# A change to a kernel

A Trainium2 kernel in raw Bass. Each change is traced through the code before it is run; then its result is given, and at the end why.

## The inputs

From the reference program:

~~~python
kernel_name = 'mk_recurrent_d1_jaxref_r8_b58ba0'
_drawn_inputs = setup_inputs
def setup_inputs(seed: int=0):
    np.random.seed(seed)
    _w = jnp.asarray
    def _L0_attn_setup():
        import jax, jax.numpy as jnp
        import numpy as np
        EMBED_DIM = 256
        NUM_HEADS = 32
        HEAD_DIM = EMBED_DIM // NUM_HEADS
        BATCH = 2
        SEQ_LEN = 256
        key = jax.random.key(seed)
        ks = jax.random.split(key, 5)
        scale = 1.0 / np.sqrt(EMBED_DIM)
        x = jax.random.normal(ks[0], (BATCH, SEQ_LEN, EMBED_DIM), dtype=jnp.float32)
        Wq = jax.random.normal(ks[1], (EMBED_DIM, EMBED_DIM), dtype=jnp.float32) * scale
        Wk = jax.random.normal(ks[2], (EMBED_DIM, EMBED_DIM), dtype=jnp.float32) * scale
        Wv = jax.random.normal(ks[3], (EMBED_DIM, EMBED_DIM), dtype=jnp.float32) * scale
        Wo = jax.random.normal(ks[4], (EMBED_DIM, EMBED_DIM), dtype=jnp.float32) * scale
        return {'x': x, 'Wq': Wq, 'Wk': Wk, 'Wv': Wv, 'Wo': Wo}
    _L0_attn_in = _L0_attn_setup()
    def _L0_ffn_setup():
        import jax, jax.numpy as jnp
        import numpy as np
        N_GROUP = 8
        TOPK_GROUP = 3
        TOP_K = 6
        ROUTED_SCALE = 1.0
        key = jax.random.key(seed)
        ks = jax.random.split(key, 8)
        B, S, H, I, E = (2, 256, 256, 128, 32)
        SI = 2 * I
        s = 0.02
        return {'hidden_states': jax.random.normal(ks[0], (B, S, H), jnp.float32), 'gate_weight': jax.random.normal(ks[1], (E, H), jnp.float32) * s, 'w1': jax.random.normal(ks[2], (E, I, H), jnp.float32) * s, 'w2': jax.random.normal(ks[3], (E, H, I), jnp.float32) * s, 'w3': jax.random.normal(ks[4], (E, I, H), jnp.float32) * s, 'sw1': jax.random.normal(ks[5], (SI, H), jnp.float32) * s, 'sw2': jax.random.normal(ks[6], (H, SI), jnp.float32) * s, 'sw3': jax.random.normal(ks[7], (SI, H), jnp.float32) * s}
    _L0_ffn_in = _L0_ffn_setup()
    _d = {'L0_attn_x': _L0_attn_in['x'], 'L0_attn_Wq': _L0_attn_in['Wq'], 'L0_attn_Wk': _L0_attn_in['Wk'], 'L0_attn_Wv': _L0_attn_in['Wv'], 'L0_attn_Wo': _L0_attn_in['Wo'], 'L0_ffn_gate_weight': _L0_ffn_in['gate_weight'], 'L0_ffn_w1': _L0_ffn_in['w1'], 'L0_ffn_w2': _L0_ffn_in['w2'], 'L0_ffn_w3': _L0_ffn_in['w3'], 'L0_ffn_sw1': _L0_ffn_in['sw1'], 'L0_ffn_sw2': _L0_ffn_in['sw2'], 'L0_ffn_sw3': _L0_ffn_in['sw3']}
    _x0 = _d['L0_attn_x']
    _d['L0_attn_x'] = jax.random.normal(jax.random.fold_in(jax.random.key(seed), 1), (8, 512, 256), dtype=_x0.dtype)
    del _x0
    return _d
def setup_inputs(seed=0):
    import zlib
    import numpy as np
    out = dict(_drawn_inputs(seed))
    spreads = {}
    factors = {'L0_attn_Wq': 7.196,
     'L0_attn_Wk': 7.267,
     'L0_attn_Wv': 7.167,
     'L0_attn_Wo': 7.189,
     'L0_ffn_gate_weight': 8.0,
     'L0_ffn_w1': 8.0,
     'L0_ffn_w2': 8.0,
     'L0_ffn_w3': 8.0,
     'L0_ffn_sw1': 7.606,
     'L0_ffn_sw2': 7.551,
     'L0_ffn_sw3': 7.53}
    for name, (base, spread) in spreads.items():
        noise = np.random.default_rng([zlib.crc32(name.encode()), seed]).standard_normal(out[name].shape)
        drawn = base * np.exp(spread * noise) if base else spread * noise
        out[name] = jnp.asarray(drawn.astype(out[name].dtype))
    for name, factor in factors.items():
        out[name] = (out[name] * factor).astype(out[name].dtype)
    return out
~~~

## The kernel

This version passes the check below. Parts that the changes do not touch are left out, as marked.

~~~python
from contextlib import ExitStack
import numpy as np
import concourse.bass as bass
from concourse import mybir
ALU = mybir.AluOpType
ACT = mybir.ActivationFunctionType
F32 = mybir.dt.float32
BF16 = mybir.dt.bfloat16
F16 = mybir.dt.float16
I32 = mybir.dt.int32
AX_X = mybir.AxisListType.X
P = 128
B, S, H = 8, 512, 256
T = B * S
TILES = T // P
TB = S // P
HC = H // P
E, I, SI = 32, 128, 256
GROUPS, TOP_GROUPS, TOP_K = 8, 3, 6
PER_GROUP = E // GROUPS
# ... lines 21 to 32 stand in the diff
X_UP, W_UP = 256.0, 64.0
PARTS = ((0, 0), (0, 1), (1, 0))
SLOT_RING = 8
ACCS = 2
class Item:
    def __init__(self, base, c, unroll):
        self.base, self.c, self.unroll = base, c, unroll
        self.n = base + c
        self.static = isinstance(base, int)
        self.slot = c % unroll
    def rounds(self, each, back=0):
        return self.base * (each // self.unroll) + each * ((self.c - back) // self.unroll)
    def behind(self, k):
        return not self.static or self.n >= k
def settle(eng, waited, item):
    if not item.static:
        eng.sem_inc(waited, 1)
def rolled(eng, total, unroll, peel, body):
    for c in range(peel):
        body(Item(0, c, unroll))
    if peel < total:
        with eng.Fori(peel // unroll, total // unroll) as r:
            for c in range(unroll):
                body(Item(r * unroll, c, unroll))
def registers(nc, engine, table, at, n, most):
# ... lines 58 to 64 stand in the diff
        for stage, lead in stages:
            if isinstance(base, int) and not 0 <= c + lead < total:
                continue
            item = Item(base, c + lead, unroll)
            if numbers:
                item.number = loaded[c + lead - least] if loaded else lambda n=item.n: numbers(n, 1)[0]
            stage(item)
    loop_to = (total - most) // unroll * unroll
    for s in range(-most, loop_from):
        step(0, s)
    with eng.Fori(loop_from // unroll, loop_to // unroll) as r:
        loaded = [lambda v=v: v for v in numbers(r * unroll + least, unroll + most - least)] if numbers else None
        for c in range(unroll):
            step(r * unroll, c, loaded)
    for s in range(loop_to, total - least):
        step(0, s)
def gated_attention_moe(nc, x, wq, wk, wvT, wo, gwT, wexp, sw13T, sw2T, out):
    with ExitStack() as ctx:
        def sb(name, shape, dt=F32):
            return ctx.enter_context(nc.sbuf_tensor(name, shape, dt))
        def sem(name):
            return ctx.enter_context(nc.semaphore(name))
# ... lines 87 to 90 left out
        acc_d = [nc.dram_tensor(f"acc{k}_d", [T + P, H], F32).ap() for k in range(ACCS)]
# ... lines 92 to 95 left out
        s_all = sb("s_all", [P, TILES * H])
# ... lines 97 to 102 left out
        def chunks(v, c=HC):
            return v.rearrange("p (c n) -> p c n", c=c)
        disp, xn, xnT = zip(*[(chunks(carve(TB * ROW), TB), chunks(carve(TB * H), TB), chunks(carve(HC * S)))
                              for _ in range(2)])
        raw_last = early[:, 0:EB * WEXP]
# ... lines 108 to 111 left out
        pad = sb("pad", [P, ROW])
        ident = sb("ident", [P, P])
        tri = sb("tri", [P, P], BF16)
        ones = sb("ones", [P, P], BF16)
        work = sb("work", [P, 9 * 512 + 2 * 1024])
        def part(at, n, c=None):
            return chunks(work[:, at:at + n], c) if c else work[:, at:at + n]
        g_s, a_s, p_s, r_s, m_s = (part(512 * k, 512, HC) for k in range(5))
        silu_s = [part(2560 + 512 * k, 512) for k in range(2)]
        hT_s = part(3584, 1024, HC)
# ... lines 122 to 132 stand in the diff
        gs, ggt, geq, gpref, gsel = (carve(gfull) for _ in range(5))
        expd = shifted
        cnt_et, inc_et, pos, wts = gt, eq, pref, scores
        sel16 = sb("sel16", [P, full], BF16)
        restart = sb("restart", [P, full])
# ... lines 138 to 153 left out
        w_off, w_col, w_row = tables
# ... lines 155 to 157 left out
        def last(k):
            return w_all[:, k * TB * H:(k + 1) * TB * H]
        accs_l = [[last((ACCS + 2) * k + n) for k in range(LAST_RING)] for n in range(ACCS)]
        g_l, o_l = ([last((ACCS + 2) * k + ACCS + n) for k in range(LAST_RING)] for n in range(2))
        ps = ctx.enter_context(nc.psum_tensor("ps", [P, 8, 512], F32))
        s_waited_dve, s_waited_pool, s_waited_sp = (sem(f"s_waited_{e}") for e in ("dve", "pool", "sp"))
        s_const = sem("s_const")
# ... lines 165 to 170 stand in the diff
        s_stats = sem("s_stats")
        s_ln = sem("s_ln")
        s_var = sem("s_var")
        s_std = sem("s_std")
# ... lines 175 to 183 left out
        s_sel = sem("s_sel")
        s_cnt = sem("s_cnt")
        s_pos = sem("s_pos")
# ... lines 187 to 192 left out
        s_g_ps, s_a_ps, s_s_ps, s_r_ps, s_m_ps = (sem(f"s_{n}_ps") for n in "gasrm")
        s_g, s_a, s_p, s_r, s_m = (sem(f"s_{n}") for n in "gaprm")
        s_ab_ps = sem("s_ab_ps")
        s_silu = sem("s_silu")
# ... lines 197 to 199 left out
        s_at_ps = sem("s_at_ps")
        s_at = sem("s_at")
# ... lines 202 to 206 left out
        s_zero = sem("s_zero")
# ... lines 208 to 210 left out
        s_ehThi, s_ehT, s_ey = (sem(n) for n in ("s_ehThi", "s_ehT", "s_ey"))
        s_add = sems("s_add", SLOT_RING)
# ... lines 213 to 215 left out
        s_out = sems("s_out", LAST_RING)
        def weights_of(b, low):
            return w16[:, bass.ds(b.n * (EB * 2 * WEXP), EB * 2 * WEXP)].rearrange(
                "p (e c) -> p e c", e=EB)[:, :, low * WEXP:(low + 1) * WEXP]
        def raw_weights(b, last):
            v = raw_last if last else w_all[:, bass.ds((b.n + 1) * (EB * WEXP), EB * WEXP)]
            return v.rearrange("p (e c) -> p e c", e=EB)
        block = ctx.enter_context(nc.Block())
        ENG = mybir.EngineType
        @block.sync
        def _(sp):
            for b in range(B):
                sp.dma_start(s_all[:, b * TB * H:(b + 1) * TB * H].rearrange("p (t c) -> p t c", c=H),
                             x_b[b]).then_inc(s_x[b], 16)
            def rows(b):
                sp.wait_ge(s_xn, b.n * TB + TB)
                settle(sp, s_waited_sp, b)
                if b.behind(2):
                    sp.wait_ge(s_disp[b.slot], b.rounds(16 * TB * TOP_K))
                sp.dma_start(disp[b.slot][:, :, 0:H], xn[b.slot]).then_inc(s_rows[b.slot], 16)
# ... lines 236 to 242 stand in the diff
                    sp.dma_start(table_d[k].rearrange("(c p) -> p c", p=P), table[:, k, :]).then_inc(s_table_d, 16)
            sp.wait_ge(s_table_d, 48)
            for k in range(3):
                sp.dma_start(tables[k][:, 1:1 + 2 * P], table_d[k:k + 1, :]).then_inc(s_tables, 16)
            sp.wait_ge(s_tables, 48)
            for k in range(2):
                sp.wait_ge(s_disp[k], 16 * TOP_K * TILES // 2)
            sp.wait_ge(s_pads, 32)
            sp.wait_ge(s_at, 2 * B)
            for k in range(2):
                sp.wait_ge(s_acc0[k], 16 * (B // 2))
            def load_slots(t, row):
                if t.behind(SLOT_RING):
                    sp.wait_ge(s_add[t.slot], t.rounds(16))
                sp.dma_start(slot[:, t.slot, :], slots_d[bass.ds(row, P), :]).then_inc(s_slot[t.slot], 16)
            def round_of_slots(base):
                for c, row in enumerate(registers(nc, ENG.SP, w_row, base, SLOT_RING, SLOTS - P)):
                    load_slots(Item(base, c, SLOT_RING), row)
            round_of_slots(0)
            sp.wait_ge(s_wlo, B)
            sp.dma_start(x_last.rearrange("p (b t c) -> p b t c", t=TB, c=H),
                         x.rearrange("(b t p) c -> p b t c", t=TB, p=P)).then_inc(s_xl, 16)
            with sp.Fori(1, SLOT_TILES // SLOT_RING) as r:
                round_of_slots(r * SLOT_RING)
            for k in range(SLOT_RING):
                sp.wait_ge(s_add[k], 16 * (SLOT_TILES // SLOT_RING))
            def load_last(b):
                for dst, src in zip(accs_l, acc_b):
                    sp.dma_start(dst[b.slot].rearrange("p (t c) -> p t c", c=H), src[b.n]).then_inc(s_fin[b.slot], 16)
            def store_out(b):
                sp.wait_ge(s_o, b.n + 1)
                sp.dma_start(out_b[b.n], o_l[b.slot].rearrange("p (t c) -> p t c", c=H)).then_inc(s_out[b.slot], 16)
            for c in range(LAST_RING):
                load_last(Item(0, c, LAST_RING))
            for c in range(B - LAST_RING):
                sp.wait_ge(s_gate, c + 1)
# ... lines 279 to 282 left out
            for k in range(LAST_RING):
                sp.wait_ge(s_out[k], 16 * (B // LAST_RING))
        @block.gpsimd
        def _(pool):
            pool.memset(ident[:], 0.0).then_inc(s_const, 1)
            pool.memset(pad[:], 0.0).then_inc(s_const, 1)
            pool.memset(tri[:], 1.0).then_inc(s_const, 1)
            pool.memset(ones[:], 1.0).then_inc(s_const, 1)
# ... lines 291 to 298 left out
            pool.affine_select(out=ident[:], in_=ident[:], compare_op=ALU.not_equal, fill=1.0,
                               base=0, pattern=[[-1, P]], channel_multiplier=1).then_inc(s_const, 1)
            pool.iota(pad[:, C_TOKEN:C_TOKEN + 1].bitcast(I32), pattern=[[0, 1]], base=T, channel_multiplier=1).then_inc(s_const, 1)
            pool.affine_select(out=tri[:], in_=tri[:], compare_op=ALU.is_gt, fill=0.0,
                               base=0, pattern=[[1, P]], channel_multiplier=-1).then_inc(s_const, 1)
            for r, n in ((restart, E), (restart4, TB), (restart8, GROUPS)):
                pool.memset(r[:].rearrange("p (t e) -> p t e", e=n)[:, :, 0:1], 0.0).then_inc(s_const, 1)
            def scatter_rows(b):
                pool.wait_ge(s_rows[b.slot], b.rounds(16) + 16)
                pool.wait_ge(s_extra, b.n + 1)
                settle(pool, s_waited_pool, b)
                for t in range(TB):
                    for k in range(TOP_K):
                        at = disp[b.slot][:, t, C_SLOT + k:C_SLOT + k + 1].bitcast(I32)
                        pool.indirect_dma_start(slots_d[:, :], bass.IndirectOffsetOnAxis(ap=at, axis=0),
                                                disp[b.slot][:, t, :], None, bounds_check=SLOTS - 1,
                                                oob_is_err=False).then_inc(s_disp[b.slot], 16)
            rolled(pool, B, 2, 0, scatter_rows)
            pool.wait_ge(s_zero, 16 * ACCS)
            def add_rows(t):
                if t.behind(ACCS):
                    pool.wait_ge(s_add[(t.slot - ACCS) % SLOT_RING], t.rounds(16, back=ACCS) + 16)
                pool.wait_ge(s_ey, t.n + 1)
# ... lines 322 to 328 stand in the diff
                pool.wait_ge(s_gate, b.n + 1)
                pool.tensor_tensor(g_l[b.slot], g_l[b.slot], s_all[:, bass.ds(b.n * (TB * H), TB * H)],
                                   ALU.mult).then_inc(s_sg, 1)
            rolled(pool, B, LAST_RING, 0, gate)
        @block.scalar
        def _(act):
# ... lines 335 to 338 left out
            def root(b):
                act.wait_ge(s_var, b.n + 1)
                act.activation(std[:], var[:], ACT.Sqrt).then_inc(s_std, 1)
            def turned(b):
                for n in range(2):
# ... lines 344 to 370 stand in the diff
                    act.wait_ge(s_y_ps, b.n * 2 + n + 1)
                    act.activation(y_s[b.slot][:, 2 * n:2 * n + 2, :],
                                   ps[:, 6 + n, :].rearrange("p (t c) -> p t c", c=H), ACT.Copy).then_inc(s_y, 1)
                act.wait_ge(s_r_ps, b.n + 1)
# ... lines 375 to 404 stand in the diff
                    act.wait_ge(s_eab_ps, t.n - 1)
                act.wait_ge(s_eT_ps, t.n + 1)
                act.activation(xT[t.slot % 2][:, 0], chunks(ps[:, t.slot % 2, 0:H]), ACT.Copy, scale=X_UP).then_inc(s_eThi, 1)
            def silu(t):
                if t.behind(2):
                    act.wait_ge(s_eh, t.n - 1)
                act.wait_ge(s_eab_ps, t.n + 1)
                act.activation(silu_e[t.slot % 2], ps[:, 2 + t.slot % 2, 0:I], ACT.Silu,
                               scale=1.0 / (X_UP * W_UP)).then_inc(s_esilu, 1)
            def turned_hidden(t):
                act.wait_ge(s_ehT_ps, t.n + 1)
                if t.behind(2):
                    act.wait_ge(s_ey_ps, t.n - 1)
# ... lines 418 to 427 stand in the diff
            def gate(b):
                act.wait_ge(s_sum, b.n * (ACCS - 1) + ACCS - 1)
                if b.behind(LAST_RING):
                    act.wait_ge(s_o, b.n - LAST_RING + 1)
                act.activation(g_l[b.slot], accs_l[0][b.slot], ACT.Silu).then_inc(s_gate, 1)
            rolled(act, B, LAST_RING, LAST_RING, gate)
        @block.tensor
        def _(pe):
            pe.wait_ge(s_const, 18)
            pe.wait_ge(s_gw, 16)
# ... lines 438 to 445 stand in the diff
                                              xn[b.slot][:, 2 * n + t, c * P:(c + 1) * P], ident[:])
                    mm.then_inc(s_xt_ps, 1)
                if b.behind(1):
                    pe.wait_ge(s_h, b.n * HC - 1)
                for t in range(TB):
                    if t % 2 == 0:
                        pe.wait_ge(s_xt, b.n * 2 + t // 2 + 1)
                    for c in range(HC):
# ... lines 454 to 459 stand in the diff
                        mm = pe.matmul(ps[:, bank, m * H:(m + 1) * H], lhs[:, k, m * P:(m + 1) * P], rhs[:, k, :],
                                       start=(k == 0), stop=(k == HC - 1))
                mm.then_inc(done, 1)
            def shared_up(b, m):
# ... lines 464 to 467 left out
                mm.then_inc(s_ab_ps, 1)
            def by_tile(b, bank, lhs, rhs, done):
                for n in range(2):
                    for t in range(2):
                        for k in range(HC):
                            at = (2 * n + t) * P
# ... lines 474 to 476 left out
            def batch(b, more=True):
                xb = xn[b.slot]
                if b.behind(1):
                    pe.wait_ge(s_m, b.n)
                for m in range(HC):
                    for t in range(TB):
                        mm = pe.matmul(ps[:, 0, m * H:(m + 1) * H], xb[:, t, m * P:(m + 1) * P], xb[:, t, :],
# ... lines 484 to 499 stand in the diff
                pe.wait_ge(s_a, b.n + 1)
                product(0, w_q, a_s, s_s_ps)
                if more:
                    turn(Item(b.base, b.c + 1, 2))
                pe.wait_ge(s_h, b.n * HC + HC)
                by_tile(b, 6, hT_s, sw2, s_y_ps)
                pe.wait_ge(s_p, b.n * HC + HC)
# ... lines 507 to 519 stand in the diff
            with pe.Fori(1, (B - 2) // 2) as r:
                for c in range(2):
                    batch(Item(r * 2, c, 2))
            batch(Item(0, B - 2, 2))
            batch(Item(0, B - 1, 2), more=False)
            pe.wait_ge(s_tables, 48)
            pe.wait_ge(s_wlo, B)
            pe.wait_ge(s_at, 2 * B)
            pe.wait_ge(s_y, 2 * B)
            def turn_rows(t):
                pe.wait_ge(s_slot[t.slot], t.rounds(16) + 16)
# ... lines 531 to 563 left out
        def _(dve):
            LN_STEPS = 8
            LINKS = 36
            def normal(b, var_done=None):
                base = b.n * LN_STEPS
                xb = s_all[:, bass.ds(b.n * (TB * H), TB * H)]
                for t in range(TB):
                    dve.bn_stats(stats[:, t, :], s_all[:, bass.ds(b.n * (TB * H) + t * H, H)]).then_inc(s_stats, 1)
                dve.wait_ge(s_stats, b.n * TB + TB)
                settle(dve, s_waited_dve, b)
                for t in range(TB):
                    ins = dve.bn_aggr(mv[:, t, :], stats[:, t, :])
                ins.then_inc(s_ln, 1)
                dve.wait_ge(s_ln, base + 1)
                dve.tensor_scalar(var[:], mv[:, :, 1], EPS, None, ALU.add).then_inc(s_var, 1)
            def normal_end(b):
                base = b.n * LN_STEPS
                dve.wait_ge(s_std, b.n + 1)
                dve.reciprocal(rough[:], std[:]).then_inc(s_ln, 1)
                dve.wait_ge(s_ln, base + 2)
                dve.tensor_tensor(newt[:], rough[:], rough[:], ALU.mult).then_inc(s_ln, 1)
                dve.wait_ge(s_ln, base + 3)
                dve.tensor_tensor(newt[:], newt[:], var[:], ALU.mult).then_inc(s_ln, 1)
                dve.wait_ge(s_ln, base + 4)
                dve.tensor_scalar(newt[:], newt[:], -0.5, 1.5, ALU.mult, ALU.add).then_inc(s_ln, 1)
                dve.wait_ge(s_ln, base + 5)
                dve.tensor_tensor(rstd[:], rough[:], newt[:], ALU.mult).then_inc(s_ln, 3)
                dve.wait_ge(s_ln, base + LN_STEPS)
                if b.behind(2):
                    dve.wait_ge(s_rows[b.slot], b.rounds(16))
                    dve.wait_ge(s_g_ps, b.n - 1)
                for t in range(TB):
                    dve.tensor_scalar(xn[b.slot][:, t, :], s_all[:, bass.ds(b.n * (TB * H) + t * H, H)],
                                      mv[:, t, 0:1], rstd[:, t:t + 1], ALU.subtract, ALU.mult).then_inc(s_xn, 1)
            links = {"n": 0, "b": None}
            def then(ins):
                links["n"] += 1
                ins.then_inc(s_chain, 1)
                dve.wait_ge(s_chain, links["b"].n * LINKS + links["n"])
            def by(v, n):
                return v.rearrange("p (t e) -> p t e", e=n)
            def spread(v, n):
                return v.unsqueeze(2).to_broadcast([P, v.shape[1], n])
            def choose(vals, n, k, above, same, prefix, chosen, again):
                settle(dve, s_waited_dve, links["b"])
                for t in range(TB):
                    ins = dve.max(top8[:, t, :], vals[:, t * n:(t + 1) * n])
# ... lines 611 to 619 left out
            def route(b):
                links["n"], links["b"] = 0, b
                dve.wait_ge(s_lg, b.n + 1)
                then(dve.tensor_reduce(row1[:], by(logits, E), AX_X, ALU.max))
                dve.tensor_tensor(by(shifted, E), by(logits, E), spread(row1[:], E), ALU.subtract).then_inc(s_shift, 1)
                dve.wait_ge(s_exp, b.n + 1)
                then(dve.tensor_reduce(row2[:], by(expd, E), AX_X, ALU.add))
                then(dve.reciprocal(row3[:], row2[:]))
                then(dve.tensor_tensor(by(scores, E), by(expd, E), spread(row3[:], E), ALU.mult))
                then(dve.tensor_reduce(gs, scores.rearrange("p (n g) -> p n g", g=PER_GROUP), AX_X, ALU.max))
                choose(gs, GROUPS, TOP_GROUPS, ggt, geq, gpref, gsel, restart8[:])
                then(dve.tensor_tensor(masked.rearrange("p (n g) -> p n g", g=PER_GROUP),
                                       scores.rearrange("p (n g) -> p n g", g=PER_GROUP),
                                       gsel.unsqueeze(2).to_broadcast([P, gfull, PER_GROUP]), ALU.mult))
                choose(masked, E, TOP_K, gt, eq, pref, sel, restart[:])
                dve.tensor_copy(sel16[:], sel).then_inc(s_sel, 1)
# ... lines 636 to 647 stand in the diff
                then(dve.tensor_tensor(pos, pos, sel, ALU.mult))
                settle(dve, s_waited_dve, b)
                for t in range(TB):
                    ins = dve.max(top8[:, t, :], pos[:, t * E:(t + 1) * E])
                then(ins)
                if b.behind(2):
                    dve.wait_ge(s_disp[b.slot], b.rounds(16 * TB * TOP_K))
# ... lines 655 to 662 left out
                ins = dve.tensor_tensor(d[:, :, C_WEIGHT:C_WEIGHT + E], by(wts, E), spread(row3[:], E), ALU.mult)
                ins.then_inc(s_extra, 1)
# ... lines 665 to 667 left out
            def hidden(b, m):
                dve.wait_ge(s_silu, b.n * HC + m + 1)
                dve.tensor_tensor(hT_s[:, m, :], silu_s[m], ps[:, 5 + 2 * m, :], ALU.mult).then_inc(s_h, 1)
            def low_weights(b, last):
                dve.wait_ge(s_whi, b.n + 1)
# ... lines 673 to 685 stand in the diff
                dve.wait_ge(s_mx, b.n + 1)
                dve.tensor_scalar(nmx[:], mx[:], -SCALE, None, ALU.mult).then_inc(s_nmx, 1)
                dve.wait_ge(s_ex, b.n * HC + HC)
                dve.reciprocal(rinv[:], rsum[:]).then_inc(s_ri, 1)
# ... lines 690 to 706 stand in the diff
                then(dve.tensor_tensor(used[:], first[:], used[:], ALU.subtract))
                then(dve.tensor_scalar(padded_i[:], used[:], float(P - 1), None, ALU.add))
                then(dve.tensor_scalar(padded_i[:], padded_i[:], -P, None, ALU.bitwise_and))
                then(dve.tensor_copy(padded[:], padded_i[:]))
                then(dve.tensor_tensor_scan(ends[:], padded[:], padded[:], 0.0, ALU.add, ALU.bypass))
                then(dve.scalar_tensor_tensor(shift[:], first[:], -1.0, ends[:], ALU.add, ALU.subtract))
                then(dve.tensor_scalar(ends[:], ends[:], 1.0 / P, None, ALU.mult))
                dve.memset(jump[:, E - 1:E], float(SLOTS))
                then(dve.tensor_tensor(jump[:, 0:E - 1], shift[:, 1:E], shift[:, 0:E - 1], ALU.subtract))
                for c in range(2):
                    ins = dve.tensor_scalar(pairs[:, c, :], ends[:], tile_f[:, c:c + 1], None, ALU.is_le)
                then(ins)
                dve.tensor_reduce(expert[:], pairs[:], AX_X, ALU.add)
                then(dve.tensor_tensor(jumps[:], pairs[:], jump[:].unsqueeze(1).to_broadcast([P, 2, E]), ALU.mult))
                then(dve.tensor_reduce(begin[:], jumps[:], AX_X, ALU.add))
                then(dve.scalar_tensor_tensor(begin[:], tile_f[:], float(P), begin[:], ALU.mult, ALU.add))
                then(dve.tensor_scalar(begin[:], begin[:], shift[:, 0:1], None, ALU.add))
                then(dve.tensor_scalar(expert[:], expert[:], float(E - 1), None, ALU.min))
# ... lines 725 to 740 stand in the diff
                for c in range(2):
# ... lines 742 to 748 stand in the diff
                                         ALU.mult, ALU.subtract).then_inc(s_eT, 1)
            def hidden_rows(t):
                dve.wait_ge(s_esilu, t.n + 1)
                if t.behind(2):
                    dve.wait_ge(s_ehT_ps, t.n - 1)
                dve.scalar_tensor_tensor(h_e[t.slot % 2], ps[:, 2 + t.slot % 2, I:2 * I], 1.0 / (X_UP * W_UP),
                                         silu_e[t.slot % 2], ALU.mult, ALU.mult).then_inc(s_eh, 1)
# ... lines 756 to 761 left out
            def sum_y(b):
                dve.wait_ge(s_fin[b.slot], b.rounds(16 * ACCS) + 16 * ACCS)
                a = [v[b.slot] for v in accs_l]
                for k in range(1, ACCS):
                    dve.tensor_tensor(a[0], a[0], a[k], ALU.add).then_inc(s_sum, 1)
                    if k < ACCS - 1:
                        dve.wait_ge(s_sum, b.n * (ACCS - 1) + k)
# ... lines 769 to 804 left out
~~~

## The check

Each version is built for the chip and then run in the instruction-level simulator with its race detector on. The run must end, and the outputs must be finite and agree with the reference within bounds. A version can fail by a data race, a semaphore race, a deadlock, NaN or inf, wrong values, a read of memory that it has not written, or a refusal by the build. The simulator fills memory that was never written with NaN and refuses most reads of bytes that still belong to an earlier tile. The race detector takes semaphore waits and drains, with what follows from them, as order. Queue order serves between TensorE's matmuls and transposes, except in the row-tile case below; on another engine it does not order a compute instruction's write after an earlier compute instruction's read, whatever the distance. It also counts as data races, when nothing orders them, two engines on one PSUM bank and 32-partition quadrant, reads included; two matmuls from different row tiles of one tiling mode into one bank and quadrant; and two Pool instructions in which different Q7 cores both read or both write the same 16 partitions, the cores being counted from each operand's start partition. A wait on an engine's compute instruction covers its earlier compute instructions. Most reads of SBUF or PSUM bytes last written under another tensor's name are refused, padding included.

## Change 1, to the kernel above

~~~diff
--- before.py
+++ after.py
@@ -21,12 +21,20 @@
 HEAD_DIM = 8
 SCALE = 1.0 / float(np.sqrt(HEAD_DIM))
 EPS = 1e-5
-SLOT_TILES = T * TOP_K // P + E
 REGION = P + T
 SLOTS = E * REGION + P
 EXTRA = 48
 ROW = H + EXTRA
 C_WEIGHT, C_TOKEN, C_SLOT = H, H + E, H + E + 1
+LAST_RING = 4
+WEXP = HC * 2 * I + H
+EB = E // B
+X_UP, W_UP = 256.0, 64.0
+PARTS = ((0, 0), (0, 1), (1, 0))
+SLOT_RING = 12
+OUT_RING = 6
+ACCS = 3
+SLOT_TILES = -(-(T * TOP_K // P + E) // SLOT_RING) * SLOT_RING
 LAST_RING = 4
 WEXP = HC * 2 * I + H
 EB = E // B
@@ -58,7 +66,7 @@
     return nc.values_load_multi_w_load_instructions(
         table[0:1, bass.ds(at + 1, n)], engines=[engine], min_val=0, max_val=most,
         skip_runtime_bounds_check_because="the tables' entries are bounded where they are computed")[1]
-def skewed(eng, total, stages, numbers=None, loop_from=2 * SLOT_RING, unroll=SLOT_RING):
+def skewed(eng, total, stages, numbers=None, loop_from=SLOT_RING, unroll=SLOT_RING):
     most = max(lead for _, lead in stages)
     least = min(lead for _, lead in stages)
     def step(base, c, loaded=None):
@@ -122,11 +130,15 @@
         y_s = [part(4608 + 1024 * k, 1024, TB) for k in range(2)]
         mx, nmx, rsum, rinv = (sb(n, [P, HC]) for n in ("mx", "nmx", "rsum", "rinv"))
         slot = part(0, SLOT_RING * ROW, SLOT_RING)
-        xT = [part(2432 + 256 * k, 256).bitcast(F16).rearrange("p (s c n) -> p s c n", s=2, c=HC) for k in range(2)]
-        silu_e = [part(2944 + 128 * k, 128) for k in range(2)]
-        h_e = [part(3200 + 128 * k, 128) for k in range(2)]
-        hT_e = [chunks(part(3456 + 128 * k, 128).bitcast(F16), 2) for k in range(2)]
-        y_e = part(3712, SLOT_RING * H, SLOT_RING)
+        at = SLOT_RING * ROW
+        xT = [part(at + H * k, H).bitcast(F16).rearrange("p (s c n) -> p s c n", s=2, c=HC) for k in range(2)]
+        at += 2 * H
+        silu_e, h_e = ([part(at + (2 * n + k) * I, I) for k in range(2)] for n in range(2))
+        at += 4 * I
+        hT_e = [chunks(part(at + I * k, I).bitcast(F16), 2) for k in range(2)]
+        at += 2 * I
+        y_e = part(at, OUT_RING * H, OUT_RING)
+        assert at + OUT_RING * H <= work.shape[1]
         w16 = w_all[:].bitcast(F16)
         full, gfull = TB * E, TB * GROUPS
         logits, shifted, scores, masked, gt, eq, pref, sel = (carve(full) for _ in range(8))
@@ -165,6 +177,7 @@
         s_w = sem("s_w")
         s_gw = sem("s_gw")
         s_wexp = sem("s_wexp")
+        s_wlast = sem("s_wlast")
         s_whi = sem("s_whi")
         s_wlo = sem("s_wlo")
         s_x = sems("s_x", B)
@@ -236,7 +249,7 @@
             rolled(sp, B, 2, 2, rows)
             sp.wait_ge(s_disp[0], 16 * TOP_K * TILES // 2)
             sp.wait_ge(s_at, 2 * (B - 1))
-            sp.dma_start(raw_last, wexp[:, (B - 1) * EB * WEXP:]).then_inc(s_wexp, 16)
+            sp.dma_start(raw_last, wexp[:, (B - 1) * EB * WEXP:]).then_inc(s_wlast, 16)
             sp.wait_ge(s_table, 1)
             with nc.allow_non_contiguous_dma(reason="three small tables"):
                 for k in range(3):
@@ -322,7 +335,7 @@
                 settle(pool, s_waited_pool, t)
                 to = slot[:, t.slot, C_TOKEN:C_TOKEN + 1].bitcast(I32)
                 pool.indirect_dma_start(acc_d[t.slot % ACCS][:, :], bass.IndirectOffsetOnAxis(ap=to, axis=0),
-                                        y_e[:, t.slot, :], None, bounds_check=T + P - 1, oob_is_err=False,
+                                        y_e[:, t.slot % OUT_RING, :], None, bounds_check=T + P - 1, oob_is_err=False,
                                         compute_op=ALU.add).then_inc(s_add[t.slot], 16)
             rolled(pool, SLOT_TILES, SLOT_RING, SLOT_RING, add_rows)
             def gate(b):
@@ -344,27 +357,43 @@
                     act.wait_ge(s_xt_ps, b.n * 2 + n + 1)
                     act.activation(xnT[b.slot][:, :, 2 * n * P:(2 * n + 2) * P].rearrange("p c (t n) -> p t c n", t=2),
                                    ps[:, 2 + n, :].rearrange("p (t c n) -> p t c n", t=2, c=HC), ACT.Copy).then_inc(s_xt, 1)
+            def gate_scores(b):
                 act.wait_ge(s_lg_ps, b.n + 1)
                 if b.behind(1):
                     act.wait_ge(s_shift, b.n)
                 act.activation(logits, ps[:, 4, 0:full], ACT.Copy).then_inc(s_lg, 1)
-            def batch(b, last=False, normal=True):
                 act.wait_ge(s_shift, b.n + 1)
                 act.activation(expd, shifted, ACT.Exp).then_inc(s_exp, 1)
+            def high_weights(b, last):
+                if last:
+                    act.wait_ge(s_wlast, 16)
+                else:
+                    act.wait_ge(s_wexp, b.n * 16 + 16)
+                if b.behind(1):
+                    act.wait_ge(s_wlo, b.n)
+                act.activation(weights_of(b, 0), raw_weights(b, last), ACT.Copy, scale=W_UP).then_inc(s_whi, 1)
+            def batch(b, normal=True, last=False):
                 if not last:
                     act.dma_start(w_all[:, bass.ds((b.n + 1) * (EB * WEXP), EB * WEXP)],
                                   wexp[:, bass.ds(b.n * (EB * WEXP), EB * WEXP)]).then_inc(s_wexp, 16)
                 act.wait_ge(s_g_ps, b.n + 1)
                 act.activation(g_s, chunks(ps[:, 0, :]), ACT.Copy).then_inc(s_g, 1)
-                for m in range(HC):
-                    act.wait_ge(s_ab_ps, b.n * HC + m + 1)
-                    act.activation(silu_s[m], ps[:, 4 + 2 * m, :], ACT.Silu).then_inc(s_silu, 1)
+                act.wait_ge(s_ab_ps, b.n * HC + 1)
+                act.activation(silu_s[0], ps[:, 4, :], ACT.Silu).then_inc(s_silu, 1)
+                act.wait_ge(s_a_ps, b.n + 1)
+                act.activation(a_s, chunks(ps[:, 1, :]), ACT.Copy).then_inc(s_a, 1)
+                act.wait_ge(s_ab_ps, b.n * HC + 2)
+                act.activation(silu_s[1], ps[:, 6, :], ACT.Silu).then_inc(s_silu, 1)
                 if not last:
                     turned(Item(b.base, b.c + 1, 2))
                 act.wait_ge(s_nmx, b.n + 1)
                 for c in range(HC):
                     act.activation(p_s[:, c, :], ps[:, 0, c * H:(c + 1) * H], ACT.Exp, bias=nmx[:, c:c + 1],
                                    scale=SCALE, accum_out=rsum[:, c:c + 1]).then_inc(s_ex, 1)
+                if last:
+                    high_weights(b, last)
+                else:
+                    gate_scores(Item(b.base, b.c + 1, 2))
                 for n in range(2):
                     if n == 0 and b.behind(2):
                         act.wait_ge(s_acc0[b.slot], b.rounds(16))
@@ -375,30 +404,37 @@
                 act.activation(r_s, chunks(ps[:, 1, :]), ACT.Copy).then_inc(s_r, 1)
                 act.wait_ge(s_y, b.n * 2 + 2)
                 act.dma_start(acc_b[0][b.n], y_s[b.slot]).then_inc(s_acc0[b.slot], 16)
+                act.wait_ge(s_m_ps, b.n + 1)
+                act.activation(m_s, chunks(ps[:, 0, :]), ACT.Copy).then_inc(s_m, 1)
+                for n in range(2):
+                    act.wait_ge(s_at_ps, b.n * 2 + n + 1)
+                    act.activation(s_all[:, bass.ds(b.n * (TB * H) + n * 2 * H, 2 * H)], ps[:, 2 + n, :], ACT.Copy).then_inc(s_at, 1)
                 if normal:
                     root(Item(b.base, b.c + 2, 2))
-                act.wait_ge(s_wexp, b.n * 16 + 16)
-                if b.behind(1):
-                    act.wait_ge(s_wlo, b.n)
-                act.activation(weights_of(b, 0), raw_weights(b, last), ACT.Copy, scale=W_UP).then_inc(s_whi, 1)
+                if not last:
+                    high_weights(b, last)
             root(Item(0, 0, 2))
+            turned(Item(0, 0, 2))
+            gate_scores(Item(0, 0, 2))
             root(Item(0, 1, 2))
-            turned(Item(0, 0, 2))
             act.wait_ge(s_const, 18)
             act.dma_start(acc_d[0][T:, :], pad[:, 0:H]).then_inc(s_zero, 16)
             act.dma_start(slots_d[E * REGION:, :], pad[:]).then_inc(s_pads, 16)
+            def zeros(a):
+                act.dma_start(a.rearrange("(t p) c -> p t c", p=P),
+                              pad[:, 0:H].unsqueeze(1).to_broadcast([P, TILES + 1, H])).then_inc(s_zero, 16)
             batch(Item(0, 0, 2))
             act.dma_start(slots_d[0:E * REGION, :].rearrange("(e r) c -> r e c", r=REGION)[0:P],
                           pad[:].unsqueeze(1).to_broadcast([P, E, ROW])).then_inc(s_pads, 16)
             batch(Item(0, 1, 2))
-            for a in acc_d[1:]:
-                act.dma_start(a.rearrange("(t p) c -> p t c", p=P),
-                              pad[:, 0:H].unsqueeze(1).to_broadcast([P, TILES + 1, H])).then_inc(s_zero, 16)
+            zeros(acc_d[1])
             with act.Fori(1, (B - 2) // 2) as r:
                 for c in range(2):
                     batch(Item(r * 2, c, 2))
+            for a in acc_d[2:]:
+                zeros(a)
             batch(Item(0, B - 2, 2), normal=False)
-            batch(Item(0, B - 1, 2), last=True, normal=False)
+            batch(Item(0, B - 1, 2), normal=False, last=True)
             act.wait_ge(s_tables, 48)
             def high_rows(t):
                 if t.behind(2):
@@ -418,10 +454,10 @@
                 act.activation(hT_e[t.slot % 2][:, 0], ps[:, 4 + t.slot % 2, 0:P], ACT.Copy).then_inc(s_ehThi, 1)
             def weigh(t):
                 column = t.number()
-                if t.behind(SLOT_RING):
-                    act.wait_ge(s_add[t.slot], t.rounds(16))
+                if t.behind(OUT_RING):
+                    act.wait_ge(s_add[(t.slot - OUT_RING) % SLOT_RING], t.rounds(16, back=OUT_RING) + 16)
                 act.wait_ge(s_ey_ps, t.n + 1)
-                act.activation(y_e[:, t.slot, :], ps[:, 6 + t.slot % 2, 0:H], ACT.Copy,
+                act.activation(y_e[:, t.slot % OUT_RING, :], ps[:, 6 + t.slot % 2, 0:H], ACT.Copy,
                                scale=slot[:, t.slot, bass.ds(column + C_WEIGHT, 1)]).then_inc(s_ey, 1)
             skewed(act, SLOT_TILES, [(high_rows, 2), (silu, 1), (turned_hidden, 0), (weigh, -1)],
                    lambda at, n: registers(nc, ENG.Activation, w_col, at, n, E - 1))
@@ -438,8 +474,8 @@
             def turn(b):
                 for n in range(2):
                     pe.wait_ge(s_xn, b.n * TB + 2 * n + 2)
-                    if n == 1 and b.behind(1):
-                        pe.wait_ge(s_pos, b.n)
+                    if n == 0 and b.behind(2):
+                        pe.wait_ge(s_at, b.n * 2 - 2)
                     for t in range(2):
                         for c in range(HC):
                             mm = pe.transpose(ps[:, 2 + n, (t * HC + c) * P:(t * HC + c + 1) * P],
@@ -454,6 +490,10 @@
                         mm = pe.matmul(ps[:, 4, t * E:(t + 1) * E], xnT[b.slot][:, c, t * P:(t + 1) * P],
                                        g_w[:, c, :], start=(c == 0), stop=(c == HC - 1))
                 mm.then_inc(s_lg_ps, 1)
+            def count(b):
+                pe.wait_ge(s_sel, b.n + 1)
+                pe.matmul(ps[:, 5, 0:full], ones[:], sel16[:], start=True, stop=True)
+                pe.matmul(ps[:, 5, full:2 * full], tri[:], sel16[:], start=True, stop=True).then_inc(s_cnt, 1)
             def product(bank, lhs, rhs, done):
                 for m in range(HC):
                     for k in range(HC):
@@ -484,16 +524,12 @@
                                        start=(t == 0), stop=(t == TB - 1))
                 mm.then_inc(s_g_ps, 1)
                 pe.wait_ge(s_lg, b.n + 1)
+                pe.wait_ge(s_pos, b.n + 1)
                 shared_up(b, 0)
                 pe.wait_ge(s_g, b.n + 1)
                 if b.behind(1):
                     pe.wait_ge(s_r, b.n)
                 product(1, g_s, w_k, s_a_ps)
-                pe.wait_ge(s_sel, b.n + 1)
-                if b.behind(1):
-                    pe.wait_ge(s_at, b.n * 2)
-                pe.matmul(ps[:, 3, 0:full], ones[:], sel16[:], start=True, stop=True)
-                pe.matmul(ps[:, 3, full:2 * full], tri[:], sel16[:], start=True, stop=True).then_inc(s_cnt, 1)
                 if b.behind(1):
                     pe.wait_ge(s_y, b.n * 2)
                 shared_up(b, 1)
@@ -507,13 +543,16 @@
                 product(1, p_s, w_o, s_r_ps)
                 pe.wait_ge(s_r, b.n + 1)
                 product(0, w_vT, r_s, s_m_ps)
+                if more:
+                    count(Item(b.base, b.c + 1, 2))
                 pe.wait_ge(s_m, b.n + 1)
                 if more:
                     pe.wait_ge(s_xt, b.n * 2 + 4)
                 else:
-                    pe.wait_ge(s_pos, b.n + 1)
+                    pe.wait_ge(s_at, b.n * 2)
                 by_tile(b, 2, xnT[b.slot], m_s, s_at_ps)
             turn(Item(0, 0, 2))
+            count(Item(0, 0, 2))
             pe.wait_ge(s_w, 16 * 6)
             batch(Item(0, 0, 2))
             batch(Item(0, 1, 2))
@@ -636,12 +675,12 @@
             def place(b):
                 et = "p (e t) -> p e t"
                 dve.wait_ge(s_cnt, b.n + 1)
-                then(dve.tensor_copy(cnt_et.rearrange("p (e t) -> p t e", t=TB), by(ps[:, 3, 0:full], E)))
+                then(dve.tensor_copy(cnt_et.rearrange("p (e t) -> p t e", t=TB), by(ps[:, 5, 0:full], E)))
                 then(dve.tensor_tensor_scan(inc_et, restart4[:], cnt_et, 0.0, ALU.mult, ALU.add))
                 then(dve.tensor_tensor(cnt_et, inc_et, cnt_et, ALU.subtract))
                 then(dve.tensor_tensor(cnt_et.rearrange(et, t=TB), cnt_et.rearrange(et, t=TB), spread(first[:], TB), ALU.add))
                 dve.tensor_tensor(first[:], first[:], inc_et.rearrange(et, t=TB)[:, :, TB - 1], ALU.add)
-                ins = dve.tensor_tensor(by(pos, E), by(ps[:, 3, full:2 * full], E),
+                ins = dve.tensor_tensor(by(pos, E), by(ps[:, 5, full:2 * full], E),
                                         cnt_et.rearrange("p (e t) -> p t e", t=TB), ALU.add)
                 ins.then_inc(s_pos, 1)
                 dve.wait_ge(s_pos, b.n + 1)
@@ -673,13 +712,7 @@
                 dve.scalar_tensor_tensor(weights_of(b, 1), raw_weights(b, last), W_UP, weights_of(b, 0),
                                          ALU.mult, ALU.subtract).then_inc(s_wlo, 1)
             def batch(b, more=True, last=False):
-                route(b)
                 hidden(b, 0)
-                dve.wait_ge(s_a_ps, b.n + 1)
-                dve.tensor_copy(a_s, chunks(ps[:, 1, :])).then_inc(s_a, 1)
-                place(b)
-                if last:
-                    slot_tiles()
                 hidden(b, 1)
                 dve.wait_ge(s_s_ps, b.n + 1)
                 dve.tensor_reduce(mx[:], chunks(ps[:, 0, :]), AX_X, ALU.max).then_inc(s_mx, 1)
@@ -690,17 +723,15 @@
                 dve.wait_ge(s_ri, b.n + 1)
                 for c in range(HC):
                     dve.tensor_scalar(p_s[:, c, :], p_s[:, c, :], rinv[:, c:c + 1], None, ALU.mult).then_inc(s_p, 1)
+                if not last:
+                    route(Item(b.base, b.c + 1, 2))
+                    place(Item(b.base, b.c + 1, 2))
                 if more:
                     normal(Item(b.base, b.c + 2, 2))
-                dve.wait_ge(s_m_ps, b.n + 1)
-                dve.tensor_copy(m_s, chunks(ps[:, 0, :])).then_inc(s_m, 1)
-                if more:
                     normal_end(Item(b.base, b.c + 2, 2))
-                if not last:
-                    low_weights(b, False)
-                for n in range(2):
-                    dve.wait_ge(s_at_ps, b.n * 2 + n + 1)
-                    dve.tensor_copy(s_all[:, bass.ds(b.n * (TB * H) + n * 2 * H, 2 * H)], ps[:, 2 + n, :]).then_inc(s_at, 1)
+                elif not last:
+                    slot_tiles()
+                low_weights(b, last)
             def slot_tiles():
                 links["n"], links["b"] = 0, Item(0, B, 2)
                 then(dve.tensor_copy(used[:], first_i[:]))
@@ -725,16 +756,20 @@
                 dve.tensor_scalar(table[:, 0, :], expert[:], float(2 * WEXP), None, ALU.mult)
                 dve.tensor_copy(table[:, 1, :], expert[:])
                 dve.tensor_scalar(table[:, 2, :], begin[:], float(SLOTS - P), None, ALU.min).then_inc(s_table, 1)
-            for c in range(2):
-                dve.wait_ge(s_x[c], 16)
-                normal(Item(0, c, 2))
-                normal_end(Item(0, c, 2))
-            for c in range(2, B):
-                dve.wait_ge(s_x[c], 16)
+            dve.wait_ge(s_x[0], 16)
+            normal(Item(0, 0, 2))
+            normal_end(Item(0, 0, 2))
             dve.wait_ge(s_const, 18)
             dve.tensor_copy(tile_f[:], tile_i[:])
             dve.tensor_copy(token[:], token_i[:])
             dve.tensor_copy(first[:], first_i[:])
+            route(Item(0, 0, 2))
+            place(Item(0, 0, 2))
+            dve.wait_ge(s_x[1], 16)
+            normal(Item(0, 1, 2))
+            normal_end(Item(0, 1, 2))
+            for c in range(2, B):
+                dve.wait_ge(s_x[c], 16)
             batch(Item(0, 0, 2))
             batch(Item(0, 1, 2))
             with dve.Fori(1, (B - 2) // 2) as r:
@@ -742,7 +777,6 @@
                     batch(Item(r * 2, c, 2))
             batch(Item(0, B - 2, 2), more=False)
             batch(Item(0, B - 1, 2), more=False, last=True)
-            low_weights(Item(0, B - 1, 2), True)
             def low_rows(t):
                 dve.wait_ge(s_eThi, t.n + 1)
                 dve.scalar_tensor_tensor(xT[t.slot % 2][:, 1], chunks(ps[:, t.slot % 2, 0:H]), X_UP, xT[t.slot % 2][:, 0],
~~~

### Trace

1. Hunks in order.
- Constants: nine lines added (`SLOT_RING = 12`, `OUT_RING = 6`, `ACCS = 3`, `SLOT_TILES = -(-(...)) * SLOT_RING`, and copies of others) before the old `LAST_RING = 4`.
- `skewed`: default `loop_from` becomes `SLOT_RING`.
- `work` layout: xT, silu_e, h_e, hT_e and y_e move by a running `at`; y_e gets OUT_RING slots.
- `s_wlast` is new, for raw_last.
- Pool `add_rows` reads `y_e[:, t.slot % OUT_RING, :]`.
- Act: `gate_scores`, `high_weights`, a_s, m_s and s_all copies, zeroing of `acc_d[2:]`; `weigh` waits on s_add with back=OUT_RING.
- PE: `turn` waits on s_at, `count` goes to bank 5, other waits shift.
- DVE: route/place run one batch ahead; slot_tiles and low_weights move.

2. Constants as Python executes them. The first hunk header is `-21,12 +21,20`, and its context ends at `EB = E // B`. The kernel's next lines are `X_UP, W_UP = ...`, `PARTS`, `SLOT_RING = 8`, `ACCS = 2`, and no hunk removes them: the next header is `-58 +66`, the same offset of 8. So SLOT_TILES is computed with 12: 4096*6/128 + 32 = 224, rounded up to 19*12 = 228. After that SLOT_RING = 8 and ACCS = 2 hold everywhere, with OUT_RING = 6.

3. Layout with 8: at = 8*304 = 2432; xT to 2944; silu_e/h_e to 3456; hT_e to 3712; y_e to 3712 + 1536 = 5248. The assert against 4608 + 2048 = 6656 holds. `acc_d[2:]` is empty. s_zero gets 16 from the pad rows of acc 0 and 16 from `zeros(acc_d[1])`, equal to 16*ACCS = 32. These close.

4. PSUM in the batches. Bank 5: `count(b+1)` follows `pe.wait_ge(s_h, b.n * HC + HC)`, after both hidden reads of b. The next `shared_up(b+1, 0)` follows `pe.wait_ge(s_pos, b.n + 1)`, after place's last read of bank 5. Banks 2/3: turn(b+1) waits for s_at >= 2b, which is the at copy of b-1; by_tile(b, 2) waits for s_xt >= 2b+4, the transpose copies of b+1. The final batch waits for s_at >= 14, batch 6's copies. Bank 4: logits of b+1 wait for s_h >= 2b+1, and hidden(b,0) follows silu 0. Banks 0 and 1 keep s_g, s_a, s_p, s_r and s_m. All close.

5. Is there a cycle in a batch? Act after exp runs gate_scores(b+1), needing logits (PE turn, after s_s product) and s_shift from route(b+1). DVE reaches route after scaling p_s, which needs only s_ex. PE's count waits for s_sel(b+1), which needs s_exp, incremented in gate_scores before the y copies. Act's root(b+2) follows the at copies, and DVE's normal_end waits there; PE needs nothing from it to produce at. Then high_weights and low_weights. For b = 7, high_weights waits for s_wlast, whose DMA needs s_disp[0] full and s_at >= 14, both from earlier batches, and for s_wlo >= 7, from DVE batch 6. slot_tiles runs in batch 6, after place(7). No cycle.

6. raw_last covers 4*768 = 3072 columns: disp[0], xn[0] and most of xnT[0], last used by even batch 6. The DMA waits for `s_at, 2 * (B - 1)` = 14 and all even scatters. Closes. In w_all, high_weights(b) overwrites raw data of b-1 only after s_wlo >= b. Closes.

7. y_e ring. Writer: `act.activation(y_e[:, t.slot % OUT_RING, :], ...)` in weigh. Reader: the indirect DMA of add_rows(t), signalled by s_add[t.slot]. Here t.slot = n % 8, then % 6.
Tiles 0..7 use buffers 0,1,2,3,4,5,0,1. Tile 6 waits for s_add[0] >= 16, tile 0's DMA, correct. Tile 7 waits for s_add[1], correct.
Tile 8 has slot 0, buffer 0, whose previous user is tile 6. Its wait is s_add[(0-6) % 8] = s_add[2], at 16*((8-6)//8) + 16 = 16 (in the rolled form r=1, c=0: base*2 + 16*(-1) + 16 = 16). That is tile 2's DMA. Tile 6 signals s_add[6].

8. Does another chain order DMA 6 before weigh(8)? weigh(8) also waits for s_ey_ps >= 9. PE rows of tile 8 need s_slot[0] >= 32; sp's load 8 waits for s_add[0] >= 16, tile 0. Act has done high_rows(11) by then, needing load 11, hence tile 3's add. To imply tile 6's add, load 14 would have to be waited for, three tiles further ahead than act's lead. Pool's own add_rows(8) waits for tile 6's add, but it comes after weigh(8) through s_ey. PE's middle stages are left out, but the tile rings it feeds are two deep and the printed wait of turn_rows is on load t only. So act's write of buffer 0 for tile 8 is unordered with the DMA's read of tile 6's rows. The same holds for tile 9 against tile 7 in buffer 1, and in each later round. By the Trainium skill's DMA page, a transfer is known to be finished only when its full semaphore count has arrived, and here act does not await that count before weigh(8).

9. Was `loop_from = 8` itself a problem? weigh at r=1, c=-1 is tile 7: slot 7, threshold 16 - 16 + 16 = 16 on s_add[1]. Correct.

10. Trip counts with 228. sp: round 0 and `Fori(1, 228 // 8)` = 1..27, so 224 loads, 28 per slot, s_slot[k] ends at 448. Pool rolled: 8 + 27*8 = 224 adds. Act's skewed: loop_to = (228-2)//8*8 = 224, and high_rows(224) comes at step 222, waiting for s_eT_ps >= 225. turn_rows(224) on PE waits for s_slot[0] >= 16*28 + 16 = 464, while only 448 ever arrives. PE and act stop; act never reaches weigh(221), pool waits for s_ey, and sp waits for its last s_add counts. That is a certain hang, but more than 200 tiles after the unordered pair of step 7.

11. Weighing: two faults follow from the leftover `SLOT_RING = 8`. The earlier one is the y_e reuse at tile 8, missing from the wait graph on every schedule, which a detector working from waits should report while the tiles run. The hang at tile 224 comes much later and would be the result only if races were not reported until the end. The forecast is a data race on y_e between act's weigh and the accumulating DMA.

Verdict before the run: it fails with a data race (chance of passing: 2 in 100).

### Result

The version failed with a data race.

~~~text
RaceCondition: Single-core race (core 0)
WRITE(work) without proper synchronization with prior op READ(work) that updates s_add6 to 16, but this WRITE only waited on s_add6 >= 0. The prior op is SDMA packets on SWDGE queue 0 (qPoolDynamic) engines 0,1,2,3,4,5,6,7,8,9,10,11,12,13,14,15 (#198 on engine 0).
Prior Instruction I-523 :  PL DMACopy out=[dt.float32@acc0_d_set:[[256, 4224], [1, 256]]] in=[dt.float32@work_set+3712:[[6656, 128], [1, 256]], dt.int32@work_set+2112:[[6656, 128], [1, 1]], R[Pool_val_4223_521]] queue=qPoolDynamic mode=Copy oob_is_err=False cce_op=AluOpType.add single_packet=False ant_dge_precooked=False  update:S[s_add6]+=16
Current Instruction I-1250 : ACT Activation out=[dt.float32@work_set+3712:[[6656, 128], [1, 256]]] in=[dt.float32@ps_set+3072:[[4096, 128], [1, 256]], 0, dt.float32@work_set:R[Activation_tmp_1248][[6656, 128], [1, 1]], 0] func=ActivationFunctionType.Copy  update:S[s_ey]++1
~~~

## Trying a fix

Steps 2 and 7 found it: I-1250 is tile 8's `weigh`, `work_set+3712` is `y_e` buffer 0, I-523 with `s_add6` is tile 6. Restoring rings of 12 and accumulators of 3 also requires `rounds` to handle 16 increments over 12 slots.

~~~diff
--- before.py
+++ after.py
@@ -41,6 +41,4 @@
 X_UP, W_UP = 256.0, 64.0
 PARTS = ((0, 0), (0, 1), (1, 0))
-SLOT_RING = 8
-ACCS = 2
 class Item:
     def __init__(self, base, c, unroll):
@@ -49,6 +47,11 @@
         self.static = isinstance(base, int)
         self.slot = c % unroll
+    turn = 0
+    def during(self, turn):
+        self.turn = turn
+        return self
     def rounds(self, each, back=0):
-        return self.base * (each // self.unroll) + each * ((self.c - back) // self.unroll)
+        whole = self.turn * each if each % self.unroll else self.base * (each // self.unroll)
+        return whole + each * ((self.c - back) // self.unroll)
     def behind(self, k):
         return not self.static or self.n >= k
@@ -62,5 +65,5 @@
         with eng.Fori(peel // unroll, total // unroll) as r:
             for c in range(unroll):
-                body(Item(r * unroll, c, unroll))
+                body(Item(r * unroll, c, unroll).during(r))
 def registers(nc, engine, table, at, n, most):
     return nc.values_load_multi_w_load_instructions(
@@ -70,9 +73,9 @@
     most = max(lead for _, lead in stages)
     least = min(lead for _, lead in stages)
-    def step(base, c, loaded=None):
+    def step(base, c, loaded=None, turn=0):
         for stage, lead in stages:
             if isinstance(base, int) and not 0 <= c + lead < total:
                 continue
-            item = Item(base, c + lead, unroll)
+            item = Item(base, c + lead, unroll).during(turn)
             if numbers:
                 item.number = loaded[c + lead - least] if loaded else lambda n=item.n: numbers(n, 1)[0]
@@ -84,5 +87,5 @@
         loaded = [lambda v=v: v for v in numbers(r * unroll + least, unroll + most - least)] if numbers else None
         for c in range(unroll):
-            step(r * unroll, c, loaded)
+            step(r * unroll, c, loaded, r)
     for s in range(loop_to, total - least):
         step(0, s)
@@ -269,7 +272,7 @@
                     sp.wait_ge(s_add[t.slot], t.rounds(16))
                 sp.dma_start(slot[:, t.slot, :], slots_d[bass.ds(row, P), :]).then_inc(s_slot[t.slot], 16)
-            def round_of_slots(base):
+            def round_of_slots(base, turn=0):
                 for c, row in enumerate(registers(nc, ENG.SP, w_row, base, SLOT_RING, SLOTS - P)):
-                    load_slots(Item(base, c, SLOT_RING), row)
+                    load_slots(Item(base, c, SLOT_RING).during(turn), row)
             round_of_slots(0)
             sp.wait_ge(s_wlo, B)
@@ -277,5 +280,5 @@
                          x.rearrange("(b t p) c -> p b t c", t=TB, p=P)).then_inc(s_xl, 16)
             with sp.Fori(1, SLOT_TILES // SLOT_RING) as r:
-                round_of_slots(r * SLOT_RING)
+                    round_of_slots(r * SLOT_RING, r)
             for k in range(SLOT_RING):
                 sp.wait_ge(s_add[k], 16 * (SLOT_TILES // SLOT_RING))
~~~

With 12 slots, tile 12 waits on `s_add[6]`, its buffer's previous user, and 228 tiles divide evenly. Passing the loop index keeps thresholds at 16 per round, where `16 // 12` would give 12. `work` ends at 6464 of 6656 columns and `s_zero` reaches 48. Remaining risks are register use for 12 or more loaded values and left-out lines that size rings or accumulators, so a pass is likely but not certain. Chance of passing: 70 in 100.

The patched version passed the check.

The run confirms the patch, which was not run on a chip: the race is gone and the check finds no other. It cures the fault and keeps rings of 12 and 6 and three accumulators, giving up nothing of the change. The `turn` hunks were not tested alone. `turn` defaults to 0, so an `Item` built in a hardware loop elsewhere with 12 slots would also need `during`. Repeated constants such as `LAST_RING = 4` remain, with equal values.

## Why change 1 failed

The deciding rule is the Trainium skill's DMA page: data has moved for certain only at the full semaphore count, here the count of the buffer's last reader. Before the change `y_e` had one buffer per slot, and `weigh` waited on `s_add[t.slot]`, so semaphore and buffer always belonged together. With the buffer at `t.slot % OUT_RING` and the wait on `s_add[(t.slot - OUT_RING) % SLOT_RING]`, they do so only if `OUT_RING` divides `SLOT_RING`: 6 divides the 12 that the change sets, but not the 8 that the old `SLOT_RING = 8` sets again below it. A chip is exposed too, since ScalarE may overwrite rows the DMA is still reading.

The trace in hindsight. The trace's forecast was right. Step 7 decided it, and step 8's search for another path held.

One slip, harmless: step 5 says scaling p_s "needs only s_ex". The code also has `dve.wait_ge(s_ri, b.n + 1)`, and DVE passes s_silu and s_s_ps first. No cycle follows.

Step 4 rests partly on the left-out body of `shared_up`, step 6 on the left-out placement of `early`, and step 8 on left-out PE stages; for step 8 the message settles the doubt.

Step 10's hang (464 awaited, 448 supplied) recounts correctly but was not reached. The patched version lacks it: 228 is 19 rounds of 12.

To carry over. When a change redefines module constants, check which assignment executes last. When a buffer is picked by a ring slot modulo a second size, check that the writer's waits cover the buffer's last reader; where the awaited slot is found by subtracting that size modulo the ring, as here, the size must divide the ring. When a ring size changes, recount every threshold that divides by it.
